# A change to a kernel

A Trainium2 kernel in raw Bass. Each change is traced through the code before it is run; then its result is given, and at the end why.

## The inputs

From the reference program:

~~~python
kernel_name = 'mk_seq_postln_d2_jaxref_r8_29ec37'
~~~

The reference program's inputs, by name, type and shape:

~~~text
L0_attn_resid_pre: float32 [8, 256, 128]
L0_attn_W_Q: float32 [16, 128, 64]
L0_attn_b_Q: float32 [16, 64]
L0_attn_W_K: float32 [16, 128, 64]
L0_attn_b_K: float32 [16, 64]
L0_attn_W_V: float32 [16, 128, 64]
L0_attn_b_V: float32 [16, 64]
L0_attn_W_O: float32 [16, 64, 128]
L0_attn_b_O: float32 [128]
L0_attn_ln1_w: float32 [128]
L0_attn_ln1_b: float32 [128]
L0_attn_ln2_w: float32 [128]
L0_attn_ln2_b: float32 [128]
L0_ffn_Wr: float32 [128, 16]
L0_ffn_br: float32 [16]
L0_ffn_W1: float32 [16, 128, 256]
L0_ffn_b1: float32 [16, 256]
L0_ffn_W2: float32 [16, 256, 128]
L0_ffn_b2: float32 [16, 128]
L1_attn_W1: float32 [1, 128]
L1_attn_b1: float32 [128]
L1_attn_W2: float32 [256, 128]
L1_ffn_wqkv: float32 [2, 128, 1536]
L1_ffn_q_scale: float32 [2, 64]
L1_ffn_k_scale: float32 [2, 64]
L1_ffn_wo: float32 [2, 512, 128]
L1_ffn_ln_g: float32 [2, 128]
L1_ffn_ln_b: float32 [2, 128]
L1_ffn_w1: float32 [2, 128, 682]
L1_ffn_b1: float32 [2, 682]
L1_ffn_w2: float32 [2, 341, 128]
L1_ffn_b2: float32 [2, 128]
~~~

## The kernel

This version passes the check below. Parts that the changes do not touch are left out, as marked.

~~~python
import concourse.bass as bass
from concourse import mybir
from contextlib import ExitStack
F32 = mybir.dt.float32
BF16 = mybir.dt.bfloat16
I32 = mybir.dt.int32
ALU = mybir.AluOpType
ACT = mybir.ActivationFunctionType
AX = mybir.AxisListType
P = 128
D = 128
B, S = 8, 256
TB = S // P
NT = B * TB
# ... lines 15 to 18 left out
PAIRS0 = H0 // 2
SLOTS = B * PAIRS0
WCOLS = 3 * P + 2
NE, HE = 16, 256
# ... lines 23 to 39 left out
def build_program(nc, A, out):
    with ExitStack() as ctx:
        def sb(name, shape, dt=F32):
            return ctx.enter_context(nc.sbuf_tensor(name, shape, dt))
        def sem(name):
            return ctx.enter_context(nc.semaphore(name))
        psum = ctx.enter_context(nc.psum_tensor("psum", [P, 8, 512], F32))
        def bank(k):
            return psum[:, k, :]
# ... lines 49 to 53 left out
        batch_rows = sb("batch_rows", [P, B])
# ... lines 55 to 67 left out
        w_qkv0 = sb("w_qkv0", [P, PAIRS0, WCOLS])
        w_o0 = sb("w_o0", [P, PAIRS0, D])
# ... lines 70 to 90 left out
        big = sb("big", [P, SLOTS * S])
# ... lines 92 to 99 left out
        def carve(which, dims, dt=F32):
# ... lines 101 to 105 left out
            assert at[which] <= (SLOTS * S, SCRATCH)[which], (which, at)
# ... lines 107 to 109 left out
        def from_scratch(*dims):
            return carve(1, dims)
# ... lines 112 to 117 left out
        x_in = sem("x_in")
        w_in = sem("w_in")
        rows_zero = sem("rows_zero")
        rows_in = [sem(f"rows_in{i}") for i in range(2)]
        qkv_in, wo_in, bias_in = sem("qkv_in"), sem("wo_in"), sem("bias_in")
        const_ready = sem("const_ready")
        vec_ps = sem("vec_ps")
        vec_ready = sem("vec_ready")
        bo_ps = sem("bo_ps")
        phase_done = sem("phase_done")
        def apart(eng):
            eng.wait_ge(const_ready, 1)
        def c_count(c, which):
            return min(2 * c + 3, 2 * NC) if which else max(2 * c, 1)
        def end_phase(eng, n):
            eng.drain().then_inc(phase_done, 1)
            eng.wait_ge(phase_done, 4 * n)
        rows_var, rows_rstd, a_xn, a_tr = (sem(n) for n in ("rows_var", "rows_rstd", "a_xn", "a_tr"))
        xn = x3
# ... lines 137 to 144 stand in the diff
        pr = [from_scratch(TB, 2, S) for i in range(2)]
        pt = [from_scratch(3 * P) for i in range(2)]
        xsum = from_scratch(B)
        vtot = from_scratch(PAIRS0 * (P + 2))
        outside = sb("outside", [P, SLOTS * 2])
        outsideT = sb("outsideT", [P, P])
        vout = sb("vout", [P, B, D])
        outside_dve, outside_pe = sem("outside_dve"), sem("outside_pe")
        XSUM, VDIAG, VOUT, TURNED = 1, 2, 3, 4
        VTOT, VPROJ, TURN = 1, 2, 3
        nb = [from_scratch(4) for i in range(2)]
        sm = [from_scratch(4) for i in range(2)]
        rs = [from_scratch(2, 2) for i in range(2)]
        zfill = sb("zfill", [P, NE * EROWS * D // (SLOTS * P)])
# ... lines 159 to 165 stand in the diff
        def scores_of(s):
            return psum[:, 2 * s:2 * s + 2, :]
        def slot_live(g):
            return not isinstance(g, int) or 0 <= g < SLOTS
        def later(count):
# ... lines 171 to 183 stand in the diff
        lg = from_scratch(NT, NE)
        ex = from_scratch(NT, NE)
        rmax = from_scratch(NT)
        rsum = from_scratch(NT)
        m8 = from_scratch(NT, 8)
# ... lines 189 to 191 left out
        (c_x0, c_top, c_o, c_mid, c_u, c_var, c_rstd, c_x1, c_xtps, c_xt, c_lg, c_sub, c_exp, c_comb,
         c_ctps, c_ct, c_yb, c_acc) = (sem(f"c_{n}") for n in (
# ... lines 194 to 198 left out
        got = [[from_big(D) for t in range(NT)] for k in range(2)]
# ... lines 200 to 224 left out
        otile = [from_scratch(D) for i in range(4)]
        base = x0
        od = nc.dram_tensor("routed_out", (TILES * P, D), F32, kind="Internal").ap()
        x_tile = [sem(f"x_tile{i}") for i in range(XB)]
        o_tile = [sem(f"o_tile{i}") for i in range(4)]
# ... lines 230 to 236 stand in the diff
        x2 = [from_big(TB, D) for _ in range(4)]
        sqj = two(from_big, TB, D)
        ssq = two(from_big, TB)
        mq = two(from_big, TB)
        rn = two(from_big, TB)
# ... lines 242 to 247 left out
        (e_var, e_rstd, e_x2, e_ssq, e_mq, e_rn, e_nrm, e_xnps, e_xn, e_sim, e_rel, e_ctr, e_log, e_sp,
         e_o, e_y, e_yvar, e_yrstd, e_x3) = (sem(f"e_{n}") for n in (
             "var", "rstd", "x2", "ssq", "mq", "rn", "nrm", "xnps", "xn", "sim", "rel", "ctr", "log",
             "sp", "o", "y", "yvar", "yrstd", "x3"))
        def batch_live(b):
            return 0 <= b < B
        def run_batches(eng, batch):
            for b in range(-3, B):
# ... lines 256 to 283 left out
        UNITS = LAYERS * B
        (f_xc, f_xT, f_hT, f_qk, f_sq, f_rot, f_add, f_ss, f_rk, f_kn, f_rq, f_rq8, f_vps, f_v, f_tr, f_trs,
         f_s, f_nb, f_e, f_p, f_r, f_pp, f_vm, f_t, f_pt0, f_pt1, f_z, f_zsb, f_wo, f_xm, f_sh, f_var, f_rstd, f_hn,
         f_h2ps, f_h2, f_g, f_a, f_gl, f_hg, f_w2, f_x, f_wqk, f_wv, f_wwo, f_wf1, f_wf2) = (
             sem(f"f_{n}") for n in (
                 "xc", "xT", "hT", "qk", "sq", "rot", "add", "ss", "rk", "kn", "rq", "rq8", "vps", "v", "tr",
                 "trs", "s", "nb", "e", "p", "r", "pp", "vm", "t", "pt0", "pt1", "z", "zsb", "wo", "xm", "sh", "var", "rstd",
                 "hn", "h2ps", "h2", "g", "a", "gl", "hg", "w2", "x", "wqk", "wv", "wwo", "wf1", "wf2"))
        layer_in = sem("layer_in")
        h_out = sem("h_out")
        def live(m):
            return not isinstance(m, int) or 0 <= m < UNITS
# ... lines 296 to 312 left out
        def run_steps(eng, step, after=None):
            full = (2, UNITS - 4)
            for n in range(-3, full[0]):
                step(n, n % 2)
            with eng.Fori(0, (full[1] - full[0]) // 2) as i:
                for s in range(2):
                    step(i * 2 + (full[0] + s), s)
            for n in range(full[1], UNITS + 2):
                step(n, n % 2)
                if after:
                    after(n - full[1])
# ... lines 324 to 326 left out
        out_sem = sem("out_sem")
# ... lines 328 to 330 left out
        def _(sp_):
# ... lines 332 to 335 left out
            for r, name in ((R_BQ, "Q"), (R_BK, "K"), (R_BV, "V")):
                sp_.dma_start(vrows[0][r:r + PAIRS0, :], A[f"L0_attn_b_{name}"].rearrange("(a two) k -> a (two k)", two=2)
# ... lines 338 to 367 left out
            for j, name in enumerate(("q", "k")):
                load(qks[:, j], A[f"L1_ffn_{name}_scale"].rearrange("a b -> (a b)").partition_broadcast(P)
                     .rearrange("p (a b) -> p a b", a=LAYERS))
            layer1_load(load, 0, ("qk", "v", "o", "f1", "f2"))
            sp_.wait_ge(phase_done, 4)
# ... lines 373 to 390 stand in the diff
                sp_.dma_start(w2all[:, :, k, :], A["L0_ffn_W2"].rearrange("e (k p) d -> k p e d", p=P)[k]
                              ).then_inc(d_w, 16)
            sp_.wait_ge(d_route, MAPPED)
            rows_of = [sp_.value_load(tile_row[0:1, j:j + 1]) for j in range(TILES)]
            sp_.wait_ge(d_sent, 2 * NT * 16)
            def fetch(j):
                if j >= XB:
                    sp_.wait_ge(d_tr, j - XB + 1)
                sp_.dma_start(xtile[j % XB], xd[bass.ds(rows_of[j], P), :]).then_inc(x_tile[j % XB], 16)
# ... lines 400 to 415 left out
            for ready in (f_wqk, f_wv, f_wwo, f_wf1, f_wf2):
                sp_.sem_inc(ready, B)
            sp_.wait_ge(f_rot, 4 * B)
# ... lines 419 to 421 left out
            sp_.sem_inc(f_wqk, B)
            sp_.wait_ge(f_vps, 2 * B)
            layer1_load(second, 1, ("v",))
            sp_.wait_ge(layer_in, n_in[0])
            sp_.sem_inc(f_wv, B)
            sp_.wait_ge(f_wo, B)
            layer1_load(second, 1, ("o",))
            sp_.wait_ge(layer_in, n_in[0])
            sp_.sem_inc(f_wwo, B)
            sp_.wait_ge(f_hg, B)
# ... lines 432 to 434 left out
            sp_.sem_inc(f_wf1, B)
            sp_.wait_ge(f_w2, B)
            layer1_load(second, 1, ("f2",))
            sp_.wait_ge(layer_in, n_in[0])
            sp_.sem_inc(f_wf2, B)
# ... lines 440 to 445 left out
        def _(pool):
# ... lines 447 to 475 left out
            pool.affine_select(out=batch_rows[:], in_=batch_rows[:], compare_op=ALU.is_ge, fill=0.0, base=0,
                               pattern=[[-H0, B]], channel_multiplier=1)
            pool.drain()
            pool.affine_select(out=batch_rows[:], in_=batch_rows[:], compare_op=ALU.is_ge, fill=0.0, base=H0 - 1,
                               pattern=[[H0, B]], channel_multiplier=-1)
# ... lines 481 to 496 left out
            def bias_add(c):
                y = x0[:, c * CH:(c + 1) * CH, :]
                pool.tensor_tensor(x3[:, c * CH:(c + 1) * CH, :], y, bo_all[:].unsqueeze(1).to_broadcast([P, CH, D]),
                                   ALU.add)
            def ln2_add(c):
                y = x0[:, c * CH:(c + 1) * CH, :]
                return pool.tensor_tensor(y, y, ln2b[:].unsqueeze(1).to_broadcast([P, CH, D]), ALU.add)
            def normalise(g, s, t):
                pool.wait_ge(b_r, g * 2 + t + 1)
# ... lines 506 to 519 stand in the diff
                    ln2_add(NC - 1)
                    pool.drain().then_inc(c_x0, 1)
            run_slots(pool, slot)
            end_phase(pool, 2)
            pool.memset(top2[:], -1.0)
            pool.drain().then_inc(c_top, 1)
# ... lines 526 to 538 left out
            pool.wait_ge(d_fill, SLOTS * 16)
            for t in range(NT):
                for k in range(2):
                    pool.indirect_dma_start(out=xd, out_offset=bass.IndirectOffsetOnAxis(ap=sloti[:, k, t:t + 1], axis=0),
                                            in_=acc[:, t, :], in_offset=None).then_inc(d_sent, 16)
            pool.wait_ge(d_route, RETURNS)
            for i in range(4):
                pool.wait_ge(o_tile[i], 16 * len(range(i, TILES, 4)))
            def gather(b):
                for t in range(b * TB, (b + 1) * TB):
# ... lines 549 to 555 stand in the diff
                pool.wait_ge(e_var, b + 1)
                pool.tensor_tensor(rstd[:, b % 2, 0:TB], ve[:, b % 2, 0:TB], mhalf[:, 0:TB], ALU.pow).then_inc(e_rstd, 1)
            def inverse_norm0(b):
                pool.wait_ge(e_mq, b + 1)
                pool.tensor_tensor(rn[b % 2][:], mq[b % 2][:], mhalf[:, 0:TB], ALU.pow).then_inc(e_rn, 1)
            def end_rstd(b):
# ... lines 562 to 577 left out
            def copy_x(m):
                pool.wait_ge(f_x, m + 1)
                if later(m):
                    pool.wait_ge(f_xT, m)
                apart(pool)
                pool.tensor_copy(xc[:], stream[:, bass.ds(m * TB, TB), :]).then_inc(f_xc, 1)
            def add_rot(m, s, i):
                j, t = 1 - i // 2, i % 2
                if later(m * 4 - 4):
# ... lines 587 to 590 left out
            def inverse_norm(m, j):
                pool.wait_ge(f_ss, m * 2 + 2 - j)
                if j == 0 and later(m):
# ... lines 594 to 596 left out
            def scale_keys(m, s):
# ... lines 598 to 600 left out
                for t in range(TB):
                    kk = qk[s][t][:, INNER:].rearrange("p (h k) -> p h k", h=H1)
                    last = pool.tensor_tensor(kk, kk, rqk[:, t, H1:].unsqueeze(2).to_broadcast([P, H1, DH]), ALU.mult)
# ... lines 604 to 607 left out
            def normalise1(m, a):
                pool.wait_ge(f_r, m * 2 + a // 2 + 1)
                pool.tensor_tensor(p1[a % 2], p1[a % 2], rs1[a % 2].unsqueeze(3).to_broadcast([P, 2, TB, P]),
                                   ALU.mult).then_inc(f_pp, 1)
            def values_there(m):
                pool.wait_ge(f_v, m * 2 + 2)
                if later(m * 4 - 4):
# ... lines 615 to 643 left out
        def _(act):
            act.wait_ge(vec_ps, 1)
            act.activation(vec[:, 0:R_B1], bank(7)[:, 0:R_B1], ACT.Copy)
            act.drain()
            act.activation(w_qkv0[:, :, 3 * P], vec[:, R_BQ:R_BQ + PAIRS0], ACT.Copy, scale=DH ** -0.5)
            act.activation(w_qkv0[:, :, 3 * P + 1], vec[:, R_BK:R_BK + PAIRS0], ACT.Copy)
            act.activation(bv_wide, vec[:, R_BV:R_BV + PAIRS0].unsqueeze(2).to_broadcast([P, PAIRS0, P]),
                           ACT.Copy).then_inc(bv_ready, 1)
            for c in range(NC):
                act.wait_ge(a_tr, c + 1)
# ... lines 654 to 667 stand in the diff
                    act.wait_ge(b_t1, g - 1)
                for h in range(2):
                    last = act.activation(pr[s][:, t, h, :], scores_of(s)[:, h, t * S:(t + 1) * S], ACT.Exp,
                                          bias=nb[s][:, 2 * t + h:2 * t + h + 1],
                                          accum_out=sm[s][:, 2 * t + h:2 * t + h + 1])
                last.then_inc(b_e, 1)
            def probs_out(g):
# ... lines 675 to 687 stand in the diff
            act.activation(vec[:, R_B1:P], bank(0)[:, R_B1:P], ACT.Copy).then_inc(vec_ready, 1)
            act.drain()
            act.wait_ge(c_o, NC)
            act.activation(w1all[:, :, HE:WROW], vec[:, R_B1:R_B1 + NE * KE].rearrange("p (e k) -> p e k", k=KE),
                           ACT.Copy).then_inc(d_b1, 1)
            for c in range(NC):
                act.wait_ge(c_xtps, c + 1)
                act.activation(xT[:, c * CH * P:(c + 1) * CH * P], bank(4 + c % 2), ACT.Copy).then_inc(c_xt, 1)
            act.wait_ge(c_sub, 1)
            act.activation(ex[:], lg[:], ACT.Exp).then_inc(c_exp, 1)
            def comb_out(c):
# ... lines 699 to 701 left out
                act.activation(combT[c % 2], bank(6)[0:NE, :], ACT.Copy).then_inc(c_ct, 1)
            for c in range(NC):
                comb_out(c)
            def gelu(j):
# ... lines 706 to 708 left out
                for kt in range(KE):
                    last = act.activation(gE[j % 3][:, kt, :], bank(UP_BANKS[j % 3])[:, kt * P:(kt + 1) * P], ACT.Gelu,
                                          bias=w1s[j % 3][:, HE + kt:HE + kt + 1])
# ... lines 712 to 721 left out
            def turned_out0(b):
# ... lines 723 to 725 left out
                act.activation(xnT[b % 4][:], bank(b % 2), ACT.Copy).then_inc(e_xn, 1)
# ... lines 727 to 729 left out
            def counter_out(b):
# ... lines 731 to 734 left out
                act.activation(z, bank(4 + b % 2)[:, 0:S], ACT.Identity, bias=vec[:, R_CB1:R_CB1 + 1])
# ... lines 736 to 740 left out
                act.activation(a, a, ACT.Ln, bias=onecol[:]).then_inc(e_log, 1)
# ... lines 742 to 749 left out
            def shift_in(m, s):
                act.wait_ge(f_xT, m + 1)
                if later(m - 1):
                    act.wait_ge(f_vps, m * 2 - 2)
                act.activation(hT[s][0:64, :], bank(5)[0:64, 0:S], ACT.Copy)
                act.activation(hT[s][64:P, 1:S], bank(5)[64:P, 0:S - 1], ACT.Copy).then_inc(f_hT, 1)
            def square(m, i):
                act.wait_ge(f_qk, m * 4 + i + 1)
                if later(m * 4 + i - 1):
                    act.wait_ge(f_rot, m * 4 + i - 1)
                act.activation(sq1[i % 2], bank(4), ACT.Square).then_inc(f_sq, 1)
            def value_out(m, s, t):
                act.wait_ge(f_vps, m * 2 + t + 1)
                if later(m * 4 - 4):
                    act.wait_ge(f_z, m * 4 - 4)
                act.activation(v1[s][:, t, :], bank(4 + t), ACT.Copy).then_inc(f_v, 1)
            def turned_out(m, s, u):
                act.wait_ge(f_tr, m * 4 + u + 1)
                if later(m * 4 - 4):
# ... lines 769 to 771 left out
                if u % 2:
                    act.activation(q1T[s][:, a:a + 2, :], src, ACT.Copy).then_inc(f_trs, 1)
                else:
                    act.activation(k1T[s][:, a:a + 2, :], src, ACT.Copy).then_inc(f_trs, 1)
            def expo(m, s, a):
                act.wait_ge(f_nb, m * 4 + a + 1)
                if later(m * 4 + a - 1):
                    act.wait_ge(f_t, m * 4 + a - 1)
                k = a % 2
                for t in range(TB):
                    for h in range(2):
                        last = act.activation(p1[k][:, h, t, :], bank(h)[:, t * P:(t + 1) * P], ACT.Exp,
                                              bias=nb1[k][:, h, t:t + 1],
                                              scale=rq8[s][:, t, 2 * a + h:2 * a + h + 1],
                                              accum_out=sm1[k][:, h, t:t + 1])
                last.then_inc(f_e, 1)
            def probs_out(m, a):
                act.wait_ge(f_t, m * 4 + a + 1)
                act.activation(pt1[0].rearrange("p h t n -> p (h t n)"), bank(2), ACT.Copy).then_inc(f_pt0, 1)
            def z_out(m, s, a):
                act.wait_ge(f_z, m * 4 + a + 1)
                if later(m - 1):
                    act.wait_ge(f_wo, m - 1)
                act.activation(oT1[s][:, a, :], bank(2 + a % 2)[:, 0:S], ACT.Copy).then_inc(f_zsb, 1)
            def normed_out(m):
                act.wait_ge(f_wf1, m + 1)
                act.wait_ge(f_h2ps, m + 1)
                act.activation(h2T[:], bank(6)[:, 0:S], ACT.Identity,
                               scale=lv[:, 0:1], bias=lv[:, 1:2]).then_inc(f_h2, 1)
            def gelus(m):
                act.wait_ge(f_g, m + 1)
                if later(m):
                    act.wait_ge(f_hg, m)
                for c, (o, w) in enumerate(FCH):
                    last = act.activation(gl[0:w, c, :], hidden_bank(1, c), ACT.Gelu, bias=lv[0:w, 5 + c:6 + c])
                last.then_inc(f_gl, 1)
            def step(n, s):
                if live(n + 2): square(n + 2, 0)
                if live(n): probs_out(n, 0)
                if live(n): expo(n, s, 1)
                if live(n + 1): value_out(n + 1, 1 - s, 0)
                if live(n): z_out(n, s, 0)
                if live(n + 1): value_out(n + 1, 1 - s, 1)
                if live(n): expo(n, s, 2)
                if live(n + 1): turned_out(n + 1, 1 - s, 0)
                if live(n + 2): square(n + 2, 1)
                if live(n): z_out(n, s, 1)
                if live(n - 1): normed_out(n - 1)
                if live(n + 3): shift_in(n + 3, 1 - s)
                if live(n): expo(n, s, 3)
# ... lines 822 to 825 left out
                if live(n): z_out(n, s, 2)
                if live(n + 1): turned_out(n + 1, 1 - s, 2)
                if live(n + 2): square(n + 2, 3)
                if live(n + 1): expo(n + 1, 1 - s, 0)
                if live(n): z_out(n, s, 3)
# ... lines 831 to 833 left out
        def _(pe):
# ... lines 835 to 845 left out
            for a in range(PAIRS0):
                mm = pe.matmul(bank(5)[:, 0:D], bv_wide[:, a, :], w_o0[:, a, :],
                               start=(a == 0), stop=(a == PAIRS0 - 1))
# ... lines 849 to 851 left out
            pe.wait_ge(outside_dve, XSUM)
            for a in range(PAIRS0):
                mm = pe.matmul(bank(4)[:, a * B:(a + 1) * B], w_qkv0[:, a, 2 * P:3 * P], xsum, start=True, stop=True)
            mm.then_inc(outside_pe, 1)
            def values_out():
                pe.wait_ge(outside_dve, VDIAG)
                for a in range(PAIRS0):
# ... lines 859 to 880 stand in the diff
                if later(g - 1):
                    pe.wait_ge(b_e, g * 2 - 2)
                for t in range(TB):
                    for h in range(2):
                        mm = pe.matmul(scores_of(s)[:, h, t * S:t * S + (t + 1) * P],
                                       qT[s][h * DH:(h + 1) * DH, t * P:(t + 1) * P],
                                       kT[s][h * DH:(h + 1) * DH, 0:(t + 1) * P], start=True, stop=True)
# ... lines 888 to 919 stand in the diff
                    pe.wait_ge(c_mid, c - 1)
                else:
                    pe.wait_ge(b_qksb, SLOTS)
                    pe.wait_ge(b_zsb, (CH // TB * PAIRS0, SLOTS)[c])
                for t in range(CH):
                    b, o = (c * CH + t) // TB, (t % TB) * P
                    for a in range(PAIRS0):
                        mm = pe.matmul(bank(6 + c % 2)[:, t * P:(t + 1) * P], zT[:, b * PAIRS0 + a, o:o + P],
                                       w_o0[:, a, :], start=(a == 0), stop=(t % TB == 1 and a == PAIRS0 - 1))
                    if t % TB == 0:
                        pe.wait_ge(outside_dve, TURNED)
# ... lines 931 to 933 left out
            run_slots(pe, slot)
            pe.wait_ge(b_zsb, SLOTS - 1)
            pe.transpose(bank(4)[:, 0:P], outside[:], ident[:]).then_inc(outside_pe, 1)
# ... lines 937 to 992 left out
            def up(j):
# ... lines 994 to 996 left out
                for kt in range(KE):
                    mm = pe.matmul(bank(UP_BANKS[j % 3])[:, kt * P:(kt + 1) * P], w1s[j % 3][:, kt * P:(kt + 1) * P],
                                   xtT[j % 3], start=True, stop=True)
                mm.then_inc(d_up, 1)
            def down(j):
# ... lines 1002 to 1004 left out
                for kt in range(KE):
                    mm = pe.matmul(bank(DOWN_BANKS[j % 3])[:, 0:D], gE[j % 3][:, kt, :],
                                   w2all[:, bass.ds(experts[j], 1), kt, :], start=(kt == 0), stop=(kt == KE - 1))
# ... lines 1008 to 1063 left out
            def turn_x(m):
                pe.wait_ge(f_xc, m + 1)
                if later(m):
                    pe.wait_ge(f_hT, m)
                if later(m - 1):
# ... lines 1069 to 1072 left out
            def project1(m, s, i):
# ... lines 1074 to 1076 left out
                if later(m * 4 + i):
                    pe.wait_ge(f_rot, m * 4 + i)
                if i == 1 and later(m):
# ... lines 1080 to 1083 left out
            def project_v(m, s, t):
                if t == 0:
                    pe.wait_ge(f_wv, m + 1)
                    pe.wait_ge(f_rot, m * 4 + (5 if live(m + 1) else 4))
                else:
                    if later(m):
                        pe.wait_ge(f_trs, m * 4)
                    else:
                        pe.wait_ge(f_hT, m + 2)
                pe.matmul(bank(4 + t), hT[s][:, t * P:(t + 1) * P], wqkv1[:, 2 * INNER:],
                          start=True, stop=True).then_inc(f_vps, 1)
# ... lines 1095 to 1114 left out
            def scores1(m, s, a):
                if a % 2 == 0:
                    pe.wait_ge(f_trs, m * 4 + a + 2)
                if later(m * 4 + a):
                    pe.wait_ge(f_e, m * 4 + a)
                for h in range(2):
                    pe.matmul(bank(h)[:, 0:S], identb[:], band[:].rearrange("p t n -> p (t n)"), start=True, stop=False,
                              skip_group_check=True)
                for t in range(TB):
                    for u in range(2):
                        for h in range(2):
# ... lines 1126 to 1133 left out
                            mm = pe.matmul(bank(h)[u * WIN:(u + 1) * WIN, t * P:t * P + n],
                                           q1T[s][h * DH:(h + 1) * DH, a, o:o + WIN], keys, start=False, stop=True,
                                           skip_group_check=True)
                mm.then_inc(f_s, 1)
            def turn_probs1(m, a):
                pe.wait_ge((f_p, f_pp)[a % 2], m * 2 + a // 2 + 1)
                if later(m * 4 + a - 1):
# ... lines 1141 to 1146 left out
            def values1(m, s, a):
# ... lines 1148 to 1151 left out
                for v, t, o, n in ((v1[s][:, 0, :], 0, 0, P), (vmid[s], 1, 0, WIN), (v1[s][:, 1, :], 1, WIN, WIN)):
                    for h in range(2):
                        mm = pe.matmul(bank(2 + a % 2)[h * DH:(h + 1) * DH, t * P + o:t * P + o + n],
                                       v[:, (2 * a + h) * DH:(2 * a + h + 1) * DH], pt1[a % 2][:, h, t, o:o + n],
                                       start=True, stop=True, skip_group_check=True)
                mm.then_inc(f_z, 1)
            def attn_out(m, s):
                pe.wait_ge(f_wwo, m + 1)
                pe.wait_ge(f_zsb, m * 4 + 4)
                if later(m):
# ... lines 1162 to 1167 left out
            def shift_mid(m, s):
                pe.wait_ge(f_xm, m + 1)
                o = bank(6)[:, S:2 * S].rearrange("p (t d) -> p t d", t=TB)
                pe.matmul(o[:, :, 0:64], ident[:], xm[s][:, :, 0:64], start=True, stop=True, skip_group_check=True)
                pe.matmul(o[:, :, 64:P], shift[:], xm[s][:, :, 64:P], start=True, stop=False, skip_group_check=True)
                pe.matmul(o[:, 1, 64:P], carry[:], xm[s][:, 0, 64:P], start=False, stop=True,
                          skip_group_check=True).then_inc(f_sh, 1)
# ... lines 1175 to 1179 left out
            def hidden(m, half_):
                if half_ == 1:
                    pe.wait_ge(f_wf1, m + 1)
                    pe.wait_ge(f_h2, m + 1)
                    pe.wait_ge(f_x, m + B)
# ... lines 1185 to 1199 left out
            def step(n, s):
# ... lines 1201 to 1206 left out
                if live(n + 1): project_v(n + 1, 1 - s, 0)
                if live(n + 1): project_v(n + 1, 1 - s, 1)
# ... lines 1209 to 1231 left out
        def _(dve):
# ... lines 1233 to 1240 left out
            def ln_apply(dst, src, n, k):
                for t in range(n):
                    last = dve.tensor_scalar(dst(t), src(t), mv[:, k, t, 0:1], rstd[:, k, t:t + 1],
                                             ALU.subtract, ALU.mult)
# ... lines 1245 to 1257 left out
            for s in range(2):
                dve.memset(scores_of(s)[:, :, P:S], 0.0)
# ... lines 1260 to 1263 left out
            dve.tensor_reduce(xsum, xT[:].rearrange("p (b t n) -> p b t n", b=B, t=TB)[:, :, 1, :], AX.X, ALU.add
                              ).then_inc(outside_dve, 1)
# ... lines 1266 to 1268 left out
            for h in range(2):
                rows = slice(h * DH, (h + 1) * DH)
                dve.tensor_copy(vtot[rows].rearrange("p (a n) -> p a n", n=P + 2)[:, :, h:h + P - 2:H0],
                                bank(4)[rows, 0:PAIRS0 * B].rearrange("p (a b) -> p a b", a=PAIRS0))
            dve.drain().then_inc(outside_dve, 1)
            mask = causal[:].unsqueeze(1).unsqueeze(1).to_broadcast([P, 2, 2, P])
            def z_out(g):
                dve.wait_ge(b_z, g + 1)
                apart(dve)
                dve.tensor_copy(zT[:, g, :], bank(7)[:, S:2 * S]).then_inc(b_zsb, 1)
            def inverse_sums(g, s, t):
                dve.wait_ge(b_e, g * 2 + t + 1)
# ... lines 1281 to 1320 stand in the diff
            run_slots(dve, slot)
            dve.wait_ge(outside_pe, TURN)
            dve.tensor_copy(outsideT[:], bank(4)[:, 0:P]).then_inc(outside_dve, 1)
            end_phase(dve, 2)
            dve.wait_ge(w_in, 16 * N_W)
            for la in range(LAYERS):
                for j in range(2):
                    for t in range(TB):
                        dve.tensor_tensor(rot[:, la, 2 * j, t, :], tab[:, 2 * j, t, :], qks[:, j, la, :], ALU.mult)
                        for a, b_ in ((0, 32), (32, 0)):
                            dve.tensor_tensor(rot[:, la, 2 * j + 1, t, a:a + 32], tab[:, 2 * j + 1, t, a:a + 32],
                                              qks[:, j, la, b_:b_ + 32], ALU.mult)
# ... lines 1333 to 1339 left out
            def post_stats(c):
# ... lines 1341 to 1344 left out
                dve.tensor_tensor(y, y, ln2w[:].unsqueeze(1).to_broadcast([P, CH, D]), ALU.mult)
# ... lines 1346 to 1368 left out
            dve.tensor_reduce(rmax[:], lg[:], AX.X, ALU.max)
# ... lines 1370 to 1372 left out
            dve.tensor_reduce(rsum[:], ex[:], AX.X, ALU.add)
# ... lines 1374 to 1376 left out
            dve.tensor_tensor(ex[:], ex[:], bc(rsum[:]), ALU.mult)
# ... lines 1378 to 1391 left out
            dve.tensor_tensor(rest[:], ex[:], sel[:], ALU.mult)
            dve.drain()
            dve.tensor_tensor(comb[:], rest[:], bc(rsum[:]), ALU.mult)
# ... lines 1395 to 1397 left out
            dve.tensor_tensor_scan(incl.rearrange("p e t -> p (e t)"), within[:].rearrange("p e t -> p (e t)"),
                                   bank(1)[:, 0:NT * NE], 0.0, ALU.mult, ALU.add)
# ... lines 1400 to 1407 left out
            dve.tensor_tensor(pos, pos, sel, ALU.mult)
            dve.drain()
            dve.tensor_reduce(slotf[:, 0, :], pos, AX.X, ALU.max)
            dve.tensor_reduce(slotf[:, 1, :], pos, AX.X, ALU.add)
# ... lines 1412 to 1416 left out
            dve.tensor_scalar(nlive, ebase[:].rearrange("p (a t) -> p a t", a=1).to_broadcast([P, NE, NT]),
                              float(P) / EROWS, None, ALU.mult)
# ... lines 1419 to 1421 left out
            dve.tensor_reduce(nt_e, nlive, AX.X, ALU.add)
            dve.drain()
            dve.tensor_tensor_scan(cum, ones[:, 0:NE], nt_e, 0.0, ALU.mult, ALU.add)
# ... lines 1425 to 1432 left out
            dve.tensor_reduce(tile_e[0:1, :], past[0:1], AX.X, ALU.add)
            dve.drain()
            dve.tensor_tensor(past[0:1], past[0:1], c1, ALU.mult)
            dve.drain()
            dve.tensor_reduce(tile_c[0:1, :], past[0:1], AX.X, ALU.max)
# ... lines 1438 to 1440 left out
            dve.scalar_tensor_tensor(tile_c[0:1, :], tile_e[0:1, :], float(NT), tile_c[0:1, :], ALU.mult, ALU.add)
            dve.drain()
            dve.tensor_scalar(tile_c[0:1, :], tile_c[0:1, :], float(P), None, ALU.mult)
# ... lines 1444 to 1449 left out
            dve.scalar_tensor_tensor(shiftc, shiftc, float(P), ebase[:], ALU.mult, ALU.subtract)
# ... lines 1451 to 1453 left out
            dve.tensor_tensor(back, back, sel, ALU.mult)
            dve.drain()
            dve.tensor_reduce(backf[:, 0, :], back, AX.X, ALU.max)
            dve.tensor_reduce(backf[:, 1, :], back, AX.X, ALU.add)
# ... lines 1458 to 1464 left out
            dve.tensor_tensor(hi, hi, comb[:], ALU.mult)
            dve.drain()
            dve.tensor_reduce(wgt[:, 0, :], hi, AX.X, ALU.add)
# ... lines 1468 to 1470 left out
            dve.tensor_reduce(wgt[:, 1, :], hi, AX.X, ALU.add)
            for c in range(NC):
                dve.wait_ge(c_yb, c + 1)
                dve.scalar_tensor_tensor(base[:, c * CH:(c + 1) * CH, :].rearrange("p t d -> p (t d)"),
                                         acc[:, c * CH:(c + 1) * CH, :].rearrange("p t d -> p (t d)"), 2.0, bank(7),
                                         ALU.mult, ALU.add).then_inc(c_acc, 1)
# ... lines 1477 to 1479 left out
            def take_weights(j):
                if j >= 3:
                    dve.wait_ge(d_g, j - 2)
                dve.tensor_copy(w1s[j % 3], w1all[:, bass.ds(experts[j], 1), :].rearrange("p a n -> p (a n)"))
# ... lines 1484 to 1496 left out
            for j in range(1, TILES + 2):
                if j < TILES:
                    take_tile(j)
                if j >= 2:
                    out_tile(j - 2)
# ... lines 1502 to 1508 stand in the diff
                dve.drain()
                for t in range(b * TB, (b + 1) * TB):
                    dve.scalar_tensor_tensor(acc[:, t, :], got[1][t], wgt[:, 1, t:t + 1], base[:, t, :],
                                             ALU.mult, ALU.add)
                dve.drain()
# ... lines 1514 to 1521 left out
            def unit_rows(b):
# ... lines 1523 to 1525 left out
                for t in range(TB):
                    last = dve.tensor_scalar(nrm[b % 2][:, t, :], x2[b % 4][:, t, :], rn[b % 2][:, t:t + 1], None, ALU.mult)
# ... lines 1528 to 1554 left out
            dve.sem_inc(f_x, B)
            def rotate(m, i):
                j, t = 1 - i // 2, i % 2
                dve.wait_ge(f_sq, m * 4 + i + 1)
                if i % 2 == 0 and later(m):
                    dve.wait_ge((f_rk, f_rq)[i // 2], m)
                o3 = lambda v: v.rearrange("p (h k) -> p h k", k=DH)
                dve.tensor_reduce(ss[:, t, j * H1:(j + 1) * H1], o3(sq1[i % 2]), AX.X, ALU.add)
                if later(m * 4 + i - 1):
# ... lines 1564 to 1568 left out
                dve.tensor_tensor(o1, src, ca, ALU.mult)
                dve.tensor_tensor(o2[:, :, 0:32], src[:, :, 32:64], cb[:, :, 0:32], ALU.mult)
                dve.tensor_tensor(o2[:, :, 32:64], src[:, :, 0:32], cb[:, :, 32:64], ALU.mult).then_inc(f_rot, 1)
# ... lines 1572 to 1575 left out
            def query_scales(m, s):
                dve.wait_ge(f_rq, m + 1)
                dve.tensor_scalar(rq8[s][:], rqk[:, :, 0:H1], 8.0, None, ALU.mult)
                dve.tensor_scalar(nrq8[s][:], rqk[:, :, 0:H1], -8.0, None, ALU.mult).then_inc(f_rq8, 1)
            def neg_max(m, s, a):
                k = a % 2
                dve.wait_ge(f_s, m * 4 + a + 1)
                dve.tensor_reduce(mx1[k][:], psum[:, 0:2, 0:S].rearrange("p h (t n) -> p h t n", t=TB), AX.X, ALU.max)
                dve.drain()
                dve.tensor_tensor(nb1[k][:], mx1[k][:], nrq8[s][:, :, 2 * a:2 * a + 2].rearrange("p t h -> p h t"),
                                  ALU.mult).then_inc(f_nb, 1)
            def normalise1(m, a):
                k = a % 2
                dve.wait_ge(f_e, m * 4 + a + 1)
                if a % 2:
                    if later(m * 2 + a // 2):
# ... lines 1592 to 1596 left out
                dve.tensor_tensor(p1[k], p1[k], rs1[k].unsqueeze(3).to_broadcast([P, 2, TB, P]), ALU.mult).then_inc(f_p, 1)
# ... lines 1598 to 1600 left out
            def residual_mid(m, s):
                dve.wait_ge(f_wo, m + 1)
                dve.tensor_tensor(xm[s][:], stream[:, bass.ds(m * TB, TB), :],
                                  bank(6)[:, 0:S].rearrange("p (t d) -> p t d", t=TB), ALU.add).then_inc(f_xm, 1)
            def residual_out(m, s):
                dve.wait_ge(f_w2, m + 1)
                dve.tensor_tensor(stream[:, bass.ds(m * TB + NT, TB), :], xm[s][:],
# ... lines 1608 to 1615 left out
            def gate(m):
                dve.wait_ge(f_a, m + 1)
                if later(m):
                    dve.wait_ge(f_w2, m)
                for c, (o, w) in enumerate(FCH):
                    last = dve.scalar_tensor_tensor(hg[0:w, c, :], hidden_bank(0, c), lv[0:w, 2 + c:3 + c],
                                                    gl[0:w, c, :], ALU.add, ALU.mult)
                last.then_inc(f_hg, 1)
            def step(n, s):
                if live(n): normalise1(n, 0)
                if live(n): neg_max(n, s, 1)
# ... lines 1627 to 1630 left out
                if live(n): neg_max(n, s, 2)
# ... lines 1632 to 1635 left out
                if live(n): neg_max(n, s, 3)
# ... lines 1637 to 1640 left out
                if live(n + 1): neg_max(n + 1, 1 - s, 0)
# ... lines 1642 to 1676 left out
def kernel(**inputs):
# ... lines 1678 to 1686 left out
    out = nc.dram_tensor("out_0", (B, S, D), F32, kind="ExternalOutput").ap()
# ... lines 1688 to 1690 left out
~~~

## The check

Each version is built for the chip and then run in the instruction-level simulator with its race detector on. The run must end, and the outputs must be finite and agree with the reference within bounds. A version can fail by a data race, a semaphore race, a deadlock, NaN or inf, wrong values, a read of memory that it has not written, or a refusal by the build. The simulator fills memory that was never written with NaN and refuses most reads of bytes that still belong to an earlier tile. The race detector takes semaphore waits and drains, with what follows from them, as order. Queue order serves between TensorE's matmuls and transposes, except in the row-tile case below; on another engine it does not order a compute instruction's write after an earlier compute instruction's read, whatever the distance. It also counts as data races, when nothing orders them, two engines on one PSUM bank and 32-partition quadrant, reads included; two matmuls from different row tiles of one tiling mode into one bank and quadrant; and two Pool instructions in which different Q7 cores both read or both write the same 16 partitions, the cores being counted from each operand's start partition. A wait on an engine's compute instruction covers its earlier compute instructions. Most reads of SBUF or PSUM bytes last written under another tensor's name are refused, padding included.

## Change 1, to the kernel above

~~~diff
--- before.py
+++ after.py
@@ -137,8 +137,8 @@
         bv_wide = acc[:, 0:PAIRS0, :]
         bv_ready = sem("bv_ready")
         bo_ready = sem("bo_ready")
-        wst = [from_scratch(WCOLS) for i in range(2)]
-        xst = [from_scratch(S) for i in range(2)]
+        wst = [from_scratch(WCOLS) for i in range(4)]
+        xst = [from_scratch(S) for i in range(4)]
         qT = [from_scratch(S) for i in range(2)]
         kT = [from_scratch(S) for i in range(2)]
         vS = [from_scratch(TB, P) for i in range(4)]
@@ -159,7 +159,7 @@
         d_fill = sem("d_fill")
         xd = nc.dram_tensor("routed_in", (NE * EROWS, D), F32, kind="Internal").ap()
         xd_fill = xd.rearrange("(g p r) d -> p g (r d)", g=SLOTS, p=P)
-        staged = [sem(f"b_staged{i}") for i in range(2)]
+        staged = [sem(f"b_staged{i}") for i in range(4)]
         (b_zero, b_qk, b_qksb, b_v, b_vsb, b_s, b_nb, b_e, b_r, b_p, b_t0, b_t1, b_pt0, b_pt1, b_z, b_zsb) = (
             sem(f"b_{n}") for n in ("zero", "qk", "qksb", "v", "vsb", "s", "nb", "e", "r", "p", "t0", "t1",
                                     "pt0", "pt1", "z", "zsb"))
@@ -171,13 +171,17 @@
             return not isinstance(count, int) or count > 0
         def run_slots(eng, slot):
             full = (2, SLOTS - 6)
-            for g in range(-3, full[0]):
-                slot(g, g % 4, g // 2)
+            for g in range(-4, full[0]):
+                slot(g, g % 4, g // 4)
             with eng.Fori(0, (full[1] - full[0]) // 4) as i:
                 for k in range(full[0], full[0] + 4):
-                    slot(i * 4 + k, k % 4, i * 2 + k // 2)
+                    slot(i * 4 + k, k % 4, i + k // 4)
             for g in range(full[1], SLOTS + 1):
-                slot(g, g % 4, g // 2)
+                slot(g, g % 4, g // 4)
+        def turned_bank(h):
+            return bank(4 + h)[:, 0:3 * P]
+        def v_bank(t):
+            return bank(4 + t)[:, 3 * P:4 * P]
         at[1] = 0
         mid = [from_scratch(CH, D) for i in range(2)]
         uC = [from_scratch(CH, D) for i in range(2)]
@@ -230,7 +234,7 @@
         SELECTED, PLACED, MAPPED, RETURNS = 1, 2, 3, 4
         (d_w, d_b1, d_route, d_rank, d_sent, d_tr, d_xT, d_up, d_g, d_down, d_out) = (
             sem(f"d_{n}") for n in ("w", "b1", "route", "rank", "sent", "tr", "xT", "up", "g", "down", "out"))
-        got_in = [sem(f"got{b}") for b in range(B)]
+        got_in = [sem(f"got{b}") for b in range(6)]
         at[0] = 0
         def two(make, *dims):
             return [make(*dims) for _ in range(2)]
@@ -373,18 +377,18 @@
             sp_.wait_ge(qkv_in, 6 * 16)
             sp_.wait_ge(b_zero, 1)
             def stage(b, a, g, s):
-                if later(g - 1):
-                    sp_.wait_ge(b_v, g - 1)
-                    sp_.wait_ge(b_qksb, g - 1)
+                if later(g - 3):
+                    sp_.wait_ge(b_v, g - 3)
+                    sp_.wait_ge(b_qksb, g - 3)
                 sp_.dma_start(wst[s][:], w_qkv0[:, a, :]).then_inc(staged[s], 16)
                 sp_.dma_start(xst[s][:], xT[:, bass.ds(b * S, S)]).then_inc(staged[s], 16)
                 sp_.dma_start(xd_fill[:, bass.ds(g, 1), :].rearrange("p a n -> p (a n)"), zfill[:]).then_inc(d_fill, 16)
             for a in range(PAIRS0):
-                stage(0, a, a, a % 2)
+                stage(0, a, a, a % 4)
             with sp_.Fori(1, B) as b:
-                with sp_.Fori(0, PAIRS0 // 2) as pp:
-                    for s in range(2):
-                        stage(b, pp * 2 + s, b * PAIRS0 + pp * 2 + s, s)
+                with sp_.Fori(0, PAIRS0 // 4) as pp:
+                    for r in range(4):
+                        stage(b, pp * 4 + r, b * PAIRS0 + pp * 4 + r, r)
             sp_.wait_ge(c_o, NC)
             sp_.dma_start(w1all[:, :, 0:HE], A["L0_ffn_W1"].rearrange("e d h -> d e h")).then_inc(d_w, 16)
             for k in range(KE):
@@ -506,14 +510,17 @@
                 n = P if t == 0 else S
                 y = pr[s][:, t, :, 0:n]
                 pool.tensor_tensor(y, y, rs[s][:, t, :].unsqueeze(2).to_broadcast([P, 2, n]), ALU.mult).then_inc(b_p, 1)
-            def slot(g, r, h):
+            def outside_probs(g, s):
+                pool.tensor_tensor(outside[:, bass.ds(g * 2, 2)], pr[s][:, 0, :, P], rs[s][:, 0, :], ALU.mult)
+            def slot(g, r, q):
                 s = r % 2
-                if isinstance(g, int) and g in (-3, -2):
-                    bias_add(2 * g + 6)
-                    bias_add(2 * g + 7)
+                if isinstance(g, int) and g in (-4, -3):
+                    bias_add(2 * g + 8)
+                    bias_add(2 * g + 9)
                     pool.drain()
-                if slot_live(g + 1): normalise(g + 1, 1 - s, 0)
-                if slot_live(g + 1): normalise(g + 1, 1 - s, 1)
+                if slot_live(g + 2): normalise(g + 2, s, 0)
+                if slot_live(g + 2): outside_probs(g + 2, s)
+                if slot_live(g + 2): normalise(g + 2, s, 1)
                 if isinstance(g, int) and g in (-1, 0, 1):
                     ln2_add(g + 1)
                 if isinstance(g, int) and g == SLOTS - 1:
@@ -549,7 +556,7 @@
                     for k in range(2):
                         pool.indirect_dma_start(out=got[k][t], out_offset=None, in_=od,
                                                 in_offset=bass.IndirectOffsetOnAxis(ap=backi[:, k, t:t + 1], axis=0)
-                                                ).then_inc(got_in[b], 16)
+                                                ).then_inc(got_in[b % 6], 16)
             gather(0)
             gather(1)
             def norm_rstd(b):
@@ -654,14 +661,15 @@
                 act.activation(xT[:, c * CH * P:(c + 1) * CH * P], bank(c), ACT.Identity,
                                scale=vec[:, R_LN1W:R_LN1W + 1], bias=vec[:, R_LN1B:R_LN1B + 1])
             end_phase(act, 1)
-            def qk_out(g, s):
+            def qk_out(g, r):
+                s = r % 2
                 act.wait_ge(b_qk, g + 1)
                 if later(g - 1):
                     act.wait_ge(b_s, g - 1)
-                act.activation(qT[s][:], bank(6)[:, 0:S], ACT.Identity, bias=wst[s][:, 3 * P:3 * P + 1],
+                act.activation(qT[s][:], bank(6)[:, 0:S], ACT.Identity, bias=wst[r][:, 3 * P:3 * P + 1],
                                scale=DH ** -0.5)
                 act.activation(kT[s][:], bank(6)[:, S:2 * S], ACT.Identity,
-                               bias=wst[s][:, 3 * P + 1:3 * P + 2]).then_inc(b_qksb, 1)
+                               bias=wst[r][:, 3 * P + 1:3 * P + 2]).then_inc(b_qksb, 1)
             def expo(g, s, t):
                 act.wait_ge(b_nb, g + 1)
                 if later(g - 1):
@@ -675,13 +683,13 @@
                 act.wait_ge(b_t0, g + 1)
                 if later(g):
                     act.wait_ge(b_z, g)
-                act.activation(pt[0][:], bank(4)[:, 0:3 * P], ACT.Copy).then_inc(b_pt0, 1)
-            def slot(g, r, h):
+                act.activation(pt[0][:], turned_bank(0), ACT.Copy).then_inc(b_pt0, 1)
+            def slot(g, r, q):
                 s = r % 2
-                if slot_live(g + 1): expo(g + 1, 1 - s, 0)
-                if slot_live(g + 1): expo(g + 1, 1 - s, 1)
                 if slot_live(g): probs_out(g)
-                if slot_live(g + 3): qk_out(g + 3, 1 - s)
+                if slot_live(g + 4): qk_out(g + 4, r)
+                if slot_live(g + 2): expo(g + 2, s, 0)
+                if slot_live(g + 2): expo(g + 2, s, 1)
             run_slots(act, slot)
             end_phase(act, 2)
             act.wait_ge(vec_ps, 2)
@@ -859,22 +867,25 @@
                     mm = pe.matmul(bank(5)[:, 0:D], vtot[:, a * P:(a + 1) * P], w_o0[:, a, :],
                                    start=(a == 0), stop=(a == PAIRS0 - 1))
                 mm.then_inc(outside_pe, 1)
-            def project(g, s, turn):
-                pe.wait_ge(staged[s], (turn + 1) * 32)
+            def project(g, r, turn):
+                pe.wait_ge(staged[r], (turn + 1) * 32)
                 if later(g):
                     pe.wait_ge(b_qksb, g)
                 for j in range(2):
-                    mm = pe.matmul(bank(6)[:, j * S:(j + 1) * S], wst[s][:, j * P:(j + 1) * P], xst[s][:],
+                    mm = pe.matmul(bank(6)[:, j * S:(j + 1) * S], wst[r][:, j * P:(j + 1) * P], xst[r][:],
                                    start=True, stop=True)
                 mm.then_inc(b_qk, 1)
-            def project_v(g, s):
+            def project_v(g, r):
+                if isinstance(g, int) and g == 0:
+                    pe.wait_ge(outside_dve, VOUT)
+                if later(g - 1):
+                    pe.wait_ge(b_pt0, g - 1)
+                    pe.wait_ge(b_pt1, g - 1)
                 if later(g):
                     pe.wait_ge(b_vsb, g)
-                if later(g - 2):
-                    pe.wait_ge(b_zsb, g - 2)
                 for t in range(TB):
-                    mm = pe.matmul(bank(7)[:, t * P:(t + 1) * P], xst[s][:, t * P:(t + 1) * P],
-                                   wst[s][:, 2 * P:3 * P], start=True, stop=True)
+                    mm = pe.matmul(v_bank(t), xst[r][:, t * P:(t + 1) * P], wst[r][:, 2 * P:3 * P],
+                                   start=True, stop=True, skip_group_check=True)
                 mm.then_inc(b_v, 1)
             def scores(g, s):
                 pe.wait_ge(b_qksb, g + 1)
@@ -888,32 +899,32 @@
                 mm.then_inc(b_s, 1)
             def turn_probs(g, s, h):
                 pe.wait_ge(b_p, g * 2 + 2)
-                if h == 1 and isinstance(g, int) and g == 0:
-                    pe.wait_ge(outside_dve, VOUT)
+                pe.wait_ge(b_vsb, min(g + 2, SLOTS) if isinstance(g, int) else g + 2)
                 for kt in range(TB):
                     for t in range(kt, TB):
-                        mm = pe.transpose(bank(4 + h)[:, (kt + t) * P:(kt + t + 1) * P],
+                        mm = pe.transpose(turned_bank(h)[:, (kt + t) * P:(kt + t + 1) * P],
                                           pr[s][:, t, h, kt * P:(kt + 1) * P], ident[:])
                 mm.then_inc((b_t0, b_t1)[h], 1)
             def values(g, r):
                 pe.wait_ge(b_pt0, g + 1)
                 pe.wait_ge(b_pt1, g + 1)
-                pe.wait_ge(b_vsb, min(g + 3, SLOTS) if isinstance(g, int) else g + 3)
+                if later(g):
+                    pe.wait_ge(b_zsb, g)
                 for kt in range(TB):
                     for h in range(2):
                         mm = pe.matmul(bank(7)[h * 64:(h + 1) * 64, S + kt * P:2 * S], vS[r][:, kt, h * 64:(h + 1) * 64],
                                        pt[h][:, kt * S:kt * S + (TB - kt) * P], start=(kt == 0), stop=(kt == TB - 1),
                                        skip_group_check=True)
                 mm.then_inc(b_z, 1)
-            def slot(g, r, h):
+            def slot(g, r, q):
                 s = r % 2
-                if slot_live(g + 2): scores(g + 2, s)
                 if slot_live(g): turn_probs(g, s, 0)
                 if slot_live(g): turn_probs(g, s, 1)
-                if slot_live(g + 2): project_v(g + 2, s)
-                if slot_live(g + 3): project(g + 3, 1 - s, h + (3 + s) // 2)
+                if slot_live(g + 4): project(g + 4, r, q + 1)
+                if slot_live(g + 3): scores(g + 3, 1 - s)
+                if slot_live(g + 2): project_v(g + 2, (r + 2) % 4)
                 if slot_live(g): values(g, r)
-                if isinstance(g, int) and g == -2:
+                if isinstance(g, int) and g == -3:
                     values_out()
             def attn_out0(c):
                 if c >= 2:
@@ -1281,40 +1292,38 @@
                 if later(g - 1):
                     dve.wait_ge(b_p, g * 2 - 2)
                 dve.reciprocal(rs[s][:, t, :], sm[s][:, 2 * t:2 * t + 2]).then_inc(b_r, 1)
-            def outside_probs(g, s):
-                dve.drain()
-                apart(dve)
-                dve.tensor_tensor(outside[:, bass.ds(g * 2, 2)], pr[s][:, 0, :, P], rs[s][:, 0, :], ALU.mult)
             def probs_out(g):
                 dve.wait_ge(b_t1, g + 1)
                 if later(g):
                     dve.wait_ge(b_z, g)
-                dve.tensor_copy(pt[1][:], bank(5)[:, 0:3 * P]).then_inc(b_pt1, 1)
+                dve.tensor_copy(pt[1][:], turned_bank(1)).then_inc(b_pt1, 1)
             def mask_scores(g, s):
                 dve.wait_ge(b_s, g + 1)
                 diagonal = scores_of(s).rearrange("p h (b n) -> p h b n", n=P)[:, :, 0:4:3, :]
                 dve.tensor_tensor(diagonal, diagonal, mask, ALU.mult)
                 dve.drain()
-            def neg_max(g, s):
-                dve.tensor_reduce(nb[s][:, 0:2], scores_of(s)[:, :, 0:P + 1], AX.X, ALU.max, negate=True)
-                dve.tensor_reduce(nb[s][:, 2:4], scores_of(s)[:, :, S:2 * S], AX.X, ALU.max,
-                                  negate=True).then_inc(b_nb, 1)
+            def neg_max(g, s, t):
+                if t == 0:
+                    dve.tensor_reduce(nb[s][:, 0:2], scores_of(s)[:, :, 0:P + 1], AX.X, ALU.max, negate=True)
+                else:
+                    dve.tensor_reduce(nb[s][:, 2:4], scores_of(s)[:, :, S:2 * S], AX.X, ALU.max,
+                                      negate=True).then_inc(b_nb, 1)
             def v_out(g, r):
                 dve.wait_ge(b_v, g + 1)
                 if later(g - 3):
                     dve.wait_ge(b_z, g - 3)
-                dve.tensor_copy(vS[r][:].rearrange("p t n -> p (t n)"), bank(7)[:, 0:S]).then_inc(b_vsb, 1)
-            def slot(g, r, h):
+                dve.tensor_copy(vS[r][:], psum[:, 4:6, 3 * P:4 * P]).then_inc(b_vsb, 1)
+            def slot(g, r, q):
                 s = r % 2
-                if slot_live(g - 1): z_out(g - 1)
-                if slot_live(g + 1): inverse_sums(g + 1, 1 - s, 0)
-                if slot_live(g + 2): mask_scores(g + 2, s)
                 if slot_live(g): probs_out(g)
+                if slot_live(g + 2): neg_max(g + 2, s, 0)
+                if slot_live(g + 1): inverse_sums(g + 1, 1 - s, 1)
+                if slot_live(g + 2): neg_max(g + 2, s, 1)
                 if slot_live(g + 2): v_out(g + 2, (r + 2) % 4)
-                if slot_live(g + 1): inverse_sums(g + 1, 1 - s, 1)
-                if slot_live(g + 1): outside_probs(g + 1, 1 - s)
-                if slot_live(g + 2): neg_max(g + 2, s)
-                if isinstance(g, int) and g == -1:
+                if slot_live(g + 3): mask_scores(g + 3, 1 - s)
+                if slot_live(g): z_out(g)
+                if slot_live(g + 2): inverse_sums(g + 2, s, 0)
+                if isinstance(g, int) and g == -3:
                     dve.wait_ge(outside_pe, VPROJ)
                     dve.tensor_tensor(vout[:], bank(5)[:, 0:D].unsqueeze(1).to_broadcast([P, B, D]),
                                       batch_rows[:].unsqueeze(2).to_broadcast([P, B, D]), ALU.mult).then_inc(outside_dve, 1)
@@ -1502,7 +1511,7 @@
                 if j + 1 < TILES:
                     take_weights(j + 1)
             def combine(b):
-                dve.wait_ge(got_in[b], TB * 2 * 16)
+                dve.wait_ge(got_in[b % 6], (b // 6 + 1) * TB * 2 * 16)
                 for t in range(b * TB, (b + 1) * TB):
                     dve.scalar_tensor_tensor(base[:, t, :], got[0][t], wgt[:, 0, t:t + 1], base[:, t, :],
                                              ALU.mult, ALU.add)
~~~

### Trace

Step 1. The hunks in order.
- `wst`, `xst`: two buffers become four, all from scratch.
- `staged`: two semaphores become four.
- `run_slots` starts at -4 and passes `g // 4`. `turned_bank(h)` is columns 0–383 of banks 4 and 5; `v_bank(t)` is columns 384–511 of the same banks.
- `got_in`: eight semaphores become six.
- `stage` waits on `g - 3` and its loop is unrolled by four.
- Pool takes over `outside_probs`, runs `normalise` for g+2, and does `bias_add` at -4 and -3.
- `gather` increments `got_in[b % 6]`.
- ACT: `qk_out` takes r, and the slot is reordered.
- PE: V moves from bank 7 to banks 4/5, with new waits and order; `values_out` moves to g = -3.
- DVE: `neg_max` is split, `v_out` reads two banks, the slot is reordered, and vout moves to -3.
- `combine` waits on `(b // 6 + 1) * TB * 2 * 16`.

Step 2. Sizes and loops. `outside` is [P, SLOTS * 2] and is transposed into 128 partitions with `ident`, so SLOTS is 64 and PAIRS0 is 8. Slots -4..1 are static, 14 trips cover 2..57, and 58..64 follow. In the loop, g = 4i+k gives g // 4 = i + k // 4, as passed. `PAIRS0 // 4` is 2, so four-way staging covers every pair.

Step 3. Space. Scratch grows by 2·(386+256) fp32, or 5136 bytes per partition. `SCRATCH` is on a line left out, so the total cannot be compared with it. Semaphores gain two and lose two.

Step 4. Staging. Can a refill land on a buffer still being read? `stage` for g waits `b_v` ≥ g-3 and `b_qksb` ≥ g-3. That means `project_v(g-4)` and `qk_out(g-4)` are done, and the latter followed `b_qk`, so all readers of buffer g % 4 are finished. Project(g+4) waits `(turn + 1) * 32` with turn = q+1: at g = -4 that is 32, at g = 0 it is 64. Each visit adds exactly 32, and the next visit is issued only after the previous full count was consumed, so partial DMA counts cannot mix.

Step 5. Banks 4/5, the riskiest sharing. Project_v(g+2) waits `b_pt0` ≥ g+1 and `b_pt1` ≥ g+1, so both copies of slot g have left the banks, and `b_vsb` ≥ g+2, so the previous V copy has too. Turn_probs(g+1) waits `b_vsb` ≥ g+3, so v_out(g+2) has finished reading. DVE's `v_out(g+2)` touches ACT's bank 4; it follows `b_v`, which follows `b_pt0` ≥ g+1, while ACT's next read follows turn(g+1), hence that v_out. No two engines meet. At g = 63 `min(g + 2, SLOTS)` gives 64, which is reached.

Step 6. Accumulation bits. The V matmuls and transposes are single operations, so clearing a bank's bits loses no open sum. `start=True` clears bits, not data, as the Trainium skill's PSUM page states, so V columns and turned columns survive each other. Bank 7 now holds only Z; `values(g)` waits `b_zsb` ≥ g before overwriting what `z_out(g-1)` reads.

Step 7. First use of banks 4/5. At g = -3 PE runs project(1), scores(0), then `values_out` into bank 5 after VDIAG, when DVE has also finished with bank 4. DVE at -3 does mask_scores(0), then waits VPROJ and raises VOUT. Project_v(0), in PE slot -2, waits VOUT. The vout read is closed, and neither engine waits on a later instruction of the other.

Step 8. Scores and ACT. Scores(g+3) waits `b_e` ≥ 2g+4, so expo(g+1) has emptied those banks; its masks and maxima precede `b_nb`. Qk_out(g+4) waits `b_s` ≥ g+3, so scores(g+2) has read the qT/kT of that parity. Expo(g+2) waits `b_t1` ≥ g+1, so turn(g) has read `pr[s]`.

Step 9. DVE split. Neg_max(g+2, 0) overwrites `nb[s]`, read by expo(g). DVE waited `b_e` ≥ 2g+2 at `inverse_sums(g, 1)` one slot earlier, which orders it. Its input was masked in the prior slot with `dve.drain()` after. Only the second reduce raises `b_nb`, and that covers the first. The increments of `b_r` stay in order: (g+1, 1), then (g+2, 0). Overwriting `rs[s]` waits `b_p` ≥ 2g-2, which covers slot g-2.

Step 10. `outside_probs` on Pool. It reads `rs[s][:, 0, :]`, ordered by the `b_r` wait of normalise t = 0, and column P of `pr`, which that normalise leaves alone with n = P. All operands are SBUF and start at partition 0, so cores keep their own partitions. The removed drain guarded a DVE read of `rs` and is no longer needed. Normalise t = 1 follows and raises `b_p`, covering it; turn_probs(63) waits `b_p` ≥ 128 on PE before `pe.transpose(bank(4)...outside)`. That also orders the reuse of `pr` and `rs`.

Step 11. Deadlock, middle slot g. Turn(g) needs inverse_sums(g, 1) and v_out(g+1), both in DVE slot g-1. Project(g+4) needs qk_out(g+3), in ACT slot g-1. Scores(g+3) needs expo(g+1), in ACT slot g-1. Project_v(g+2) needs both probs_out(g), first in their slots and fed by turn(g). ACT qk_out(g+4) needs project(g+4), earlier in PE's slot than anything needing this ACT slot's expo. DVE's last item needs expo(g+2, 0), fed by `neg_max` earlier. No cycle shows. At the tail z_out(63) runs in slot 63 with values(63).

Step 12. Shapes and Pool extras. `vS[r][:]` is [P, 2, 128] and `psum[:, 4:6, 384:512]` is the same. `bias_add` covers 0..3 via 2g+8 and 2g+9. `ln2_add` still follows the drain.

Step 13. `got_in`. Each gather adds 4·16 = 64; batches 6 and 7 wait 128 on semaphores 0 and 1. Could gather(6) satisfy combine(0)'s wait early? Only if Pool issues it before that wait passed. Gathers 0 and 1 come first, and the Pool loop has `norm_rstd` waiting on `e_var`; the placement of later gathers is left out, so this stays unsettled, with no printed line showing a race.

Step 14. No fault is found in printed lines. The riskiest new access is V in banks 4/5, closed by `pe.wait_ge(b_pt0, g - 1)`, its `b_pt1` twin and the `b_vsb` wait in `turn_probs`. Residual risks are the unseen `SCRATCH` and gather placement. A pass is expected.

Verdict before the run: it passes the check (chance of passing: 82 in 100).

### Result

The version passed the check. It also gave the right result on a Trainium2 chip.

## Why change 1 passed

A near version failed with a data race:

~~~text
PsumBankConflict: PSUM bank conflict (core 0): DVE READ(psum) and the earlier PE WRITE(psum) both use PSUM bank 5, partitions 0-31, and nothing orders them: the earlier instruction is PE instruction #57 and engine DVE is only synchronized with PE instructions through #49.
Prior Instruction I-2962 :  PE Matmult out=[dt.float32@psum_set+2560:[[4096, 128], [1, 128]]] in=[dt.float32@w_o0_set+896:[[1024, 128], [1, 128]], dt.float32@scratch_set+8336:[[11264, 128], [1, 128]]] start_tensor_calc=False stop_tensor_calc=True tile_size=(128, 128) tile_position=(0, 0)  update:S[outside_pe]++1
[cut]
~~~

From that version to this one:

~~~diff
--- before.py
+++ after.py
@@ -877,6 +877,6 @@
                 mm.then_inc(b_qk, 1)
             def project_v(g, r):
-                if isinstance(g, int) and g < 2:
-                    pe.wait_ge(outside_dve, (VDIAG, VOUT)[g])
+                if isinstance(g, int) and g == 0:
+                    pe.wait_ge(outside_dve, VOUT)
                 if later(g - 1):
                     pe.wait_ge(b_pt0, g - 1)
@@ -925,5 +925,5 @@
                 if slot_live(g + 2): project_v(g + 2, (r + 2) % 4)
                 if slot_live(g): values(g, r)
-                if isinstance(g, int) and g == -2:
+                if isinstance(g, int) and g == -3:
                     values_out()
             def attn_out0(c):
@@ -1324,5 +1324,5 @@
                 if slot_live(g): z_out(g)
                 if slot_live(g + 2): inverse_sums(g + 2, s, 0)
-                if isinstance(g, int) and g == -2:
+                if isinstance(g, int) and g == -3:
                     dve.wait_ge(outside_pe, VPROJ)
                     dve.tensor_tensor(vout[:], bank(5)[:, 0:D].unsqueeze(1).to_broadcast([P, B, D]),
~~~

Slot V now lies in banks 4 and 5 and shares bank 5 with `values_out`, which accumulates 8 matmuls into `bank(5)[:, 0:D]`. That start-up overlap is the easiest place to break. The checker's rule decides it: two engines on one bank and quadrant need an order, even at disjoint columns. The PSUM page treats such overlap as a real collision.

In the near version PE slot -2 ran `project_v(0)`, waiting only for VDIAG, and then `values_out`. DVE slot -2 ran `v_out(0)`, which waits `b_v` ≥ 1, before it waited for VPROJ. Nothing kept that read away from the later matmuls. The message fits: DVE is synchronized through PE #49, likely the last V matmul, and the write is #57, eight later. Its operand `w_o0_set+896` is a = 7 (7·128), the last of the eight. The printed part of the message names no DVE instruction, but between VDIAG and the VPROJ wait `v_out(0)` is the only read of bank 5 in DVE's slots.

In this version `values_out` and the DVE wait `dve.wait_ge(outside_pe, VPROJ)` stand at g = -3, so DVE passes VPROJ before `v_out(0)`. PE's `project_v(0)` waits `pe.wait_ge(outside_dve, VOUT)`, so the `vout` read of bank 5 has finished before V is written.

The trace in hindsight. The forecast was right. Step 7 decided it: it places `values_out` and the VPROJ wait in slot -3 and closes the `vout` read with VOUT, the order the near version lacked. Step 5 closes the steady state of the same banks. Steps 3 and 13 rested on left-out lines. The pass settles that scratch fits with the extra 5136 bytes, 2·(386+256)·4, and that the build accepts it. It also shows that the checker found no race on the six `got_in` semaphores; the chip run gave the right result.

To carry over. When a pipeline stage moves into PSUM banks that a one-off start-up computation also uses, check by bank rather than by column, on every engine, that the one-off's writes and reads finish before the first pipelined write and read there.
